# Edge phase: new schedule for the GpSimd queue's share of the softmax, and a new lag for the weighted sums and accumulations

A Trainium2 kernel in raw Bass, reviewed for correctness before it was run.

## The reference

~~~python
import numpy as np
import jax
import jax.numpy as jnp
def _softmax(x, axis=-1):
    return jax.nn.softmax(x, axis=axis)
def _gelu(x):
    return jax.nn.gelu(x, approximate=True)
def _silu(x):
    return jax.nn.silu(x)
def _sigmoid(x):
    return jax.nn.sigmoid(x)
def _layernorm(x, axis=-1, eps=1e-05):
    m = jnp.mean(x, axis=axis, keepdims=True)
    v = jnp.var(x, axis=axis, keepdims=True)
    return (x - m) / jnp.sqrt(v + eps)
def _scatter_add(tgt, idx, src, axis=0):
    return tgt.at[idx].add(src)
def _segment_sum(src, seg, n):
    return jax.ops.segment_sum(src, seg, n)
kernel_name = 'mk_gnn_ffn_d1_gnn_r8_88466e'
def setup_inputs(seed: int=0):
    np.random.seed(seed)
    _w = jnp.asarray
    def _rec_inputs():
        import jax
        import jax.numpy as jnp
        _gk = jax.random.key(seed)
        x = -8.776e-05 + 1 * jax.random.normal(jax.random.fold_in(_gk, 1), (6250, 256), jnp.float32)
        _s = jax.random.randint(jax.random.fold_in(_gk, 2), (50000,), 0, 6250, jnp.int32)
        _d = jax.random.randint(jax.random.fold_in(_gk, 3), (50000,), 0, 6250, jnp.int32)
        _loop = jnp.arange(6250, dtype=jnp.int32)
        src = jnp.concatenate([_s, _d, _loop])
        dst = jnp.concatenate([_d, _s, _loop])
        _o = jnp.argsort(dst, stable=True)
        src = src[_o]
        dst = dst[_o]
        edge_attr_256 = 2.93046e-05 + 1.00006 * jax.random.normal(jax.random.fold_in(_gk, 11), (106250, 256), jnp.float32)
        return (x, src, dst, edge_attr_256)
    x, src, dst, edge_attr_256 = _rec_inputs()
    def _L0_gnn_setup():
        import jax, jax.numpy as jnp
        import numpy as np
        N, E, D = (2500, 40000, 256)
        H, C = (8, 32)
        key = jax.random.key(seed)
        ks = jax.random.split(key, 12)
        s = 1.0 / np.sqrt(D)
        return {'x': jax.random.normal(ks[0], (N, D), jnp.float32), 'edge_index': jax.random.randint(ks[1], (2, E), 0, N, jnp.int64), 'edge_attr': jax.random.normal(ks[2], (E, D), jnp.float32), 'Wq': jax.random.normal(ks[3], (D, H * C), jnp.float32) * s, 'bq': jnp.zeros((H * C,), jnp.float32), 'Wk': jax.random.normal(ks[4], (D, H * C), jnp.float32) * s, 'bk': jnp.zeros((H * C,), jnp.float32), 'Wv': jax.random.normal(ks[5], (D, H * C), jnp.float32) * s, 'bv': jnp.zeros((H * C,), jnp.float32), 'We': jax.random.normal(ks[6], (D, H * C), jnp.float32) * s, 'Ws': jax.random.normal(ks[7], (D, H * C), jnp.float32) * s, 'bs': jnp.zeros((H * C,), jnp.float32)}
    _L0_gnn_all = _L0_gnn_setup()
    _L0_gnn_in = {k: v for k, v in _L0_gnn_all.items() if k in ('Wq', 'bq', 'Wk', 'bk', 'Wv', 'bv', 'We', 'Ws', 'bs')}
    del _L0_gnn_all
    def _L0_ffn_setup():
        import jax, jax.numpy as jnp
        import numpy as np
        D_MODEL = 256
        EXPERT_DIM = 512
        NUM_EXPERTS = 8
        TOP_K = 2
        SEQ_LEN = 256
        BATCH = 2
        key = jax.random.key(seed)
        ks = jax.random.split(key, 8)
        s = 0.02
        x = jax.random.normal(ks[0], (SEQ_LEN, BATCH, D_MODEL), dtype=jnp.float32)
        Wg = jax.random.normal(ks[1], (D_MODEL, NUM_EXPERTS), dtype=jnp.float32) * s
        bg = jax.random.normal(ks[2], (NUM_EXPERTS,), dtype=jnp.float32) * s
        bias = jnp.zeros((NUM_EXPERTS,), dtype=jnp.float32)
        W1 = jax.random.normal(ks[3], (NUM_EXPERTS, D_MODEL, EXPERT_DIM), dtype=jnp.float32) * s
        b1 = jax.random.normal(ks[4], (NUM_EXPERTS, EXPERT_DIM), dtype=jnp.float32) * s
        W2 = jax.random.normal(ks[5], (NUM_EXPERTS, EXPERT_DIM, D_MODEL), dtype=jnp.float32) * s
        b2 = jax.random.normal(ks[6], (NUM_EXPERTS, D_MODEL), dtype=jnp.float32) * s
        return {'x': x, 'Wg': Wg, 'bg': bg, 'bias': bias, 'W1': W1, 'b1': b1, 'W2': W2, 'b2': b2}
    _L0_ffn_all = _L0_ffn_setup()
    _L0_ffn_in = {k: v for k, v in _L0_ffn_all.items() if k in ('Wg', 'bg', 'bias', 'W1', 'b1', 'W2', 'b2')}
    del _L0_ffn_all
    return {'x': x, 'src': src, 'dst': dst, 'edge_attr_256': edge_attr_256, 'L0_gnn_Wq': _L0_gnn_in['Wq'], 'L0_gnn_bq': _L0_gnn_in['bq'], 'L0_gnn_Wk': _L0_gnn_in['Wk'], 'L0_gnn_bk': _L0_gnn_in['bk'], 'L0_gnn_Wv': _L0_gnn_in['Wv'], 'L0_gnn_bv': _L0_gnn_in['bv'], 'L0_gnn_We': _L0_gnn_in['We'], 'L0_gnn_Ws': _L0_gnn_in['Ws'], 'L0_gnn_bs': _L0_gnn_in['bs'], 'L0_ffn_Wg': _L0_ffn_in['Wg'], 'L0_ffn_bg': _L0_ffn_in['bg'], 'L0_ffn_bias': _L0_ffn_in['bias'], 'L0_ffn_W1': _L0_ffn_in['W1'], 'L0_ffn_b1': _L0_ffn_in['b1'], 'L0_ffn_W2': _L0_ffn_in['W2'], 'L0_ffn_b2': _L0_ffn_in['b2']}
def reference(x, src, dst, edge_attr_256, L0_gnn_Wq, L0_gnn_bq, L0_gnn_Wk, L0_gnn_bk, L0_gnn_Wv, L0_gnn_bv, L0_gnn_We, L0_gnn_Ws, L0_gnn_bs, L0_ffn_Wg, L0_ffn_bg, L0_ffn_bias, L0_ffn_W1, L0_ffn_b1, L0_ffn_W2, L0_ffn_b2):
    import jax
    import jax.numpy as jnp
    def _L0_gnn_ref(x, edge_index, edge_attr, Wq, bq, Wk, bk, Wv, bv, We, Ws, bs):
        import jax, jax.numpy as jnp
        import numpy as np
        N, E, D = (2500, 40000, 256)
        H, C = (8, 32)
        n = x.shape[0]
        src, dst = (edge_index[0], edge_index[1])
        q = (x @ Wq + bq).reshape(n, H, C)
        k = (x @ Wk + bk).reshape(n, H, C)
        v = (x @ Wv + bv).reshape(n, H, C)
        e = (edge_attr @ We).reshape(-1, H, C)
        kj = k[src] + e
        alpha = jnp.einsum('ehc,ehc->eh', q[dst], kj) / jnp.sqrt(jnp.float32(C))
        amax = jax.ops.segment_max(alpha, dst, num_segments=n)
        ea = jnp.exp(alpha - amax[dst])
        denom = jax.ops.segment_sum(ea, dst, num_segments=n)
        alpha = ea / (denom[dst] + 1e-16)
        msg = (v[src] + e) * alpha[:, :, None]
        out = jax.ops.segment_sum(msg, dst, num_segments=n)
        out = out.reshape(n, H * C) + (x @ Ws + bs)
        return out
    def _L0_ffn_ref(x, Wg, bg, bias, W1, b1, W2, b2):
        import jax, jax.numpy as jnp
        import numpy as np
        D_MODEL = 256
        EXPERT_DIM = 512
        NUM_EXPERTS = 8
        TOP_K = 2
        SEQ_LEN = 256
        BATCH = 2
        x_flat = x.reshape(-1, D_MODEL)
        gate_logits = x_flat @ Wg + bg + bias
        topk_vals, topk_idx = jax.lax.top_k(gate_logits, TOP_K)
        topk_w = jax.nn.softmax(topk_vals, axis=-1)
        combine = (jax.nn.one_hot(topk_idx, NUM_EXPERTS, dtype=x.dtype) * topk_w[..., None]).sum(axis=1)
        h = jax.nn.relu(jnp.einsum('td,edh->teh', x_flat, W1) + b1)
        y = jnp.einsum('teh,ehd->ted', h, W2) + b2
        out = jnp.einsum('ted,te->td', y, combine)
        return out.reshape(x.shape)
    edge_index = jnp.stack([src, dst])
    x = x + _L0_gnn_ref(_layernorm(x, axis=-1), edge_index, edge_attr_256, L0_gnn_Wq, L0_gnn_bq, L0_gnn_Wk, L0_gnn_bk, L0_gnn_Wv, L0_gnn_bv, L0_gnn_We, L0_gnn_Ws, L0_gnn_bs)
    x = x + _L0_ffn_ref(_layernorm(x, axis=-1)[None], L0_ffn_Wg, L0_ffn_bg, L0_ffn_bias, L0_ffn_W1, L0_ffn_b1, L0_ffn_W2, L0_ffn_b2)[0]
    return x
_drawn_inputs = setup_inputs
def setup_inputs(seed=0):
    import zlib
    import numpy as np
    out = dict(_drawn_inputs(seed))
    spreads = {'L0_gnn_bq': (0.0, 0.1),
     'L0_gnn_bk': (0.0, 2.0),
     'L0_gnn_bv': (0.0, 0.1),
     'L0_gnn_bs': (0.0, 0.1),
     'L0_ffn_bias': (0.0, 0.27)}
    factors = {'L0_ffn_bg': 6.558, 'L0_ffn_b1': 21.366, 'L0_ffn_b2': 6.105}
    for name, (base, spread) in spreads.items():
        noise = np.random.default_rng([zlib.crc32(name.encode()), seed]).standard_normal(out[name].shape)
        drawn = base * np.exp(spread * noise) if base else spread * noise
        out[name] = jnp.asarray(drawn.astype(out[name].dtype))
    for name, factor in factors.items():
        out[name] = (out[name] * factor).astype(out[name].dtype)
    return out
~~~

## The kernel before

This version passed the check below.

Parts that the change does not touch are left out, as marked.

~~~python
from contextlib import ExitStack
import concourse.bass as bass
from concourse import mybir
F32 = mybir.dt.float32
I32 = mybir.dt.int32
ALU = mybir.AluOpType
ACT = mybir.ActivationFunctionType
AX_X = mybir.AxisListType.X
P = 128
H = 8
CH = 16
BIG = 2.0 ** 100
PAD_DST = 1 << 20
LN_EPS = 1e-5
N_KV = 4
N_A = 4
N_W = 4
TOP = 2
def ceil_div(a, b):
    return -(-a // b)
def gnn_ffn(nc, x, src, dst, edge_attr, Wq, bq, Wk, bk, Wv, bv, We, Ws, bs, Wg, bg, gbias, W1, b1, W2, b2, out):
    N, D = x.shape
    E = edge_attr.shape[0]
    C = D // H
    KD = D // P
    NT = ceil_div(N, P)
    ET = ceil_div(E, P)
    NTAIL = N - (NT - 1) * P
    ETAIL = E - (ET - 1) * P
    NR = NT * P
    NCH = ceil_div(NT + ET - 1, CH)
    NCH += 1 - NCH % 2
    IT = NCH * CH
    IB = ceil_div(IT, P)
    RB = ceil_div(ET, P)
    SCALE = float(C) ** -0.5
    CP = C + 1
    UW = H * CP
    NE, _, F = W1.shape
    KF = F // P
    NB = (NR * TOP + NE * (P - 1)) // P
    assert D == 2 * P and H * C == D and 0 < ETAIL < P and NT < P
    with ExitStack() as ctx:
        def sb(name, shape, dt=F32, c=ctx):
            return c.enter_context(nc.sbuf_tensor(name, shape, dt))
        def sem(name, c=ctx):
            return c.enter_context(nc.semaphore(name))
# ... lines 48 to 76 left out
        def dram(name, shape, dt=F32):
            return nc.dram_tensor(name, shape, dt, kind="Internal").ap()
# ... lines 79 to 95 left out
        chunk_tile = sb("chunk_tile", [P, NCH])
        assert NT * NE <= IT and TOP * NT <= IT and NB <= IT
        assert 2 * NB <= IT
        take_i = src_idx[:, 0:NB]
# ... lines 100 to 116 left out
        with ExitStack() as c1:
            def sb1(name, shape, dt=F32):
                return sb(name, shape, dt, c1)
            def ps1(name, shape):
                return c1.enter_context(nc.psum_tensor(name, shape, F32))
# ... lines 122 to 183 left out
            IH = IT // 2
            assert IH <= 512
            def rows_in(b, total=IT):
                return min(P, total - b * P)
            nfl = 2 if IT % P and IT >= P else 1
            block = c1.enter_context(nc.Block())
            @block.sync
# ... lines 191 to 353 left out
        with ExitStack() as c2:
            def sb2(name, shape, dt=F32):
                return sb(name, shape, dt, c2)
            def ps2(name, shape):
                return c2.enter_context(nc.psum_tensor(name, shape, F32))
# ... lines 359 to 396 left out
                grant(act, "xnT_ready")
                act.wait_ge(s["var_ready"], 1)
                nc.scalar.activation(sd[:, :], vp[:, :], ACT.Sqrt).then_inc(s["sd_ready"], 1)
                def tile(j, par):
                    act.wait_ge(s["xn_turned"], at("xn_turned", j))
                    act.wait_ge(s["projected"], at("projected", j - 2))
                    nc.scalar.copy(xnT[par][:, :], ps_t[par][:, 0:D]).then_inc(s["xnT_ready"], 1)
                over_tiles(act, tile)
            @block.tensor
            def _(pe):
                grant(pe, "xn_turned", "projected")
                pe.wait_ge(proj_loaded, 16 * 10)
                def turn(j, par):
                    pe.wait_ge(s["xn_ready"], at("xn_ready", j))
                    pe.wait_ge(s["xnT_ready"], at("xnT_ready", j - 2))
                    for k in range(KD):
                        last = nc.tensor.transpose(ps_t[par][:, k * P:(k + 1) * P], xn[par][:, k * P:(k + 1) * P], ident[:, :])
                    last.then_inc(s["xn_turned"], 1)
                def project(j, par):
                    pe.wait_ge(s["xnT_ready"], at("xnT_ready", j))
                    pe.wait_ge(s["q_out"], at("q_out", j - 2))
                    pe.wait_ge(s["kv_out_ready"], at("kv_out_ready", j - 2))
                    pe.wait_ge(s["skip_half"], at("skip_half", j - 2))
                    for h in range(2):
                        for k in range(KD):
                            last = nc.tensor.matmul(ps_p[par][:, h * 512:(h + 1) * 512], xnT[par][:, k * P:(k + 1) * P],
                                                    w4[:, k, h * 512:(h + 1) * 512], start=(k == 0), stop=(k == KD - 1))
                    last.then_inc(s["projected"], 1)
                turn(0, 0)
                with pe.Fori(0, (NT - 1) // 2) as g:
                    turn(g * 2 + 1, 1)
                    project(g * 2, 0)
                    turn(g * 2 + 2, 0)
                    project(g * 2 + 1, 1)
                for j in range(NT - 1 - (NT - 1) % 2, NT):
                    if j + 1 < NT:
                        turn(j + 1, (j + 1) % 2)
                    project(j, j % 2)
            @block.vector
            def _(dve):
                v = nc.vector
                grant(dve, "q_out", "kv_out_ready", "skip_half", "stored0", "stored1")
                v.memset(q_sb[:, NT, :], 0.0)
                dve.wait_ge(proj_loaded, 16 * 10)
                dve.sem_inc(s["dve_pace"], 1)
                layernorm_stats(dve, over_tiles, s, flat(x_sb[:, :, :]), stat, mv, vp, sd, (r0, r1, r2, r3), rstd)
                def normalise(j, par):
                    dve.wait_ge(s["xn_turned"], at("xn_turned", j - 2))
                    v.tensor_scalar(xn[par][:, :], flat(x_sb[:, :, :])[:, bass.ds(j * D, D)], flat(mv[:, :, :])[:, bass.ds(j * 2, 1)],
                                    rstd[:, bass.ds(j, 1)], ALU.subtract, ALU.mult).then_inc(s["xn_ready"], 1)
                def evacuate(j, par):
                    dve.wait_ge(stored[par], (j - par) * 16 + 16)
                    dve.wait_ge(s["projected"], at("projected", j))
                    v.tensor_tensor(kv_out[par][:, :], ps_p[par][:, D:3 * D], b4[:, D:3 * D], ALU.add).then_inc(s["kv_out_ready"], 1)
                    v.tensor_tensor(skip_out[par][:, :], ps_p[par][:, 3 * D:4 * D], b4[:, 3 * D:4 * D], ALU.add).then_inc(s["skip_half"], 1)
                    v.tensor_tensor(flat(q_sb[:, :, :])[:, bass.ds(j * D, D)], ps_p[par][:, 0:D], b4[:, 0:D], ALU.add).then_inc(s["q_out"], 1)
                    dve.wait_ge(s["skip_half"], at("skip_half", j))
                    v.tensor_tensor(skip_out[par][:, :], skip_out[par][:, :], flat(x_sb[:, :, :])[:, bass.ds(j * D, D)],
                                    ALU.add).then_inc(s["skip_out_ready"], 1)
                normalise(0, 0)
                normalise(1, 1)
                with dve.Fori(0, (NT - 2) // 2) as g:
                    normalise(g * 2 + 2, 0)
                    evacuate(g * 2, 0)
                    normalise(g * 2 + 3, 1)
                    evacuate(g * 2 + 1, 1)
                for j in range(2 * ((NT - 2) // 2), NT):
                    if j + 2 < NT:
                        normalise(j + 2, j % 2)
                    evacuate(j, j % 2)
        c_w4.close()
        with ExitStack() as c3:
            def sb3(name, shape, dt=F32):
                return sb(name, shape, dt, c3)
            def ps3(name, shape):
                return c3.enter_context(nc.psum_tensor(name, shape, F32))
            KW = 2 * P + H
            we_sb = sb3("we_sb", [P, KD, D])
            a_ring = sb3("a_ring", [P, N_A, D])
            kv_ring = sb3("kv_ring", [P, N_KV, 2 * D])
            aT = [sb3(f"aT{i}", [P, D + P]) for i in range(2)]
            kqq = [sb3(f"kqq{i}", [P, D]) for i in range(2)]
            ve_ke = sb3("ve_ke", [P, 2 * CH + 2, UW])
            sel = sb3("sel", [P, 2, CH, P])
            alpha = [sb3(f"alpha{i}", [P, P]) for i in range(2)]
            w_ring = sb3("w_ring", [P, N_W, UW])
            idx_c = sb3("idx_c", [P, 2, CH], I32)
            apart = [sb3(f"apart{i}", [P, P]) for i in range(2)]
            run_c = [sb3(f"run_c{i}", [P, P]) for i in range(2)]
            ea = [sb3(f"ea{i}", [P, P]) for i in range(2)]
            spread_mask = sb3("spread_mask", [P, P])
            resets = sb3("resets", [P, P + 1])
            off_first = sb3("off_first", [P, P])
            off_last = sb3("off_last", [P, P])
            key_prev = sb3("key_prev", [P, 1])
            not_f = sb3("not_f", [P, KW])
            not_l = sb3("not_l", [P, KW])
            ranked = sb3("ranked", [P, KW])
            scan_f = sb3("scan_f", [P, P])
            scan_b = sb3("scan_b", [P, P])
            least1 = sb3("least1", [P, P])
            least2 = sb3("least2", [P, P])
            shifted = sb3("shifted", [P, P])
            min_f = sb3("min_f", [P, 1])
            min_l = [sb3(f"min_l{i}", [P, 1]) for i in range(2)]
            factor = sb3("factor", [P, H])
            ps_t = [ps3(f"ps_t3{i}", [P, 512]) for i in range(2)]
            ps_e = [ps3(f"ps_e{i}", [P, 512]) for i in range(2)]
            ps_u = [ps3(f"ps_u{i}", [P, 512]) for i in range(2)]
            ps_ak = ps3("ps_ak", [P, 512])
            ps_rx = ps3("ps_rx", [P, 512])
            ps_a, ps_k = ps_ak[:, 0:P], ps_ak[:, P:P + KW]
            ps_r, ps_x, ps_d = ps_rx[:, 0:KW], ps_rx[:, KW:KW + P], ps_rx[:, KW + P:KW + P + H]
            s, at, grant = counters(c3, a_turned=N_A, aT_ready=2, e_ready=2, ve_added=N_KV, kq_ready=2,
                                    alpha_ready=0, apart_ready=0, sel_ready=0, weighted=2 * CH, summed=2 * CH, acc_added=2,
                                    idx_copied=0, mask_spread=0, keyed=0, keys_apart=0, key_kept=0, offs_ready=0, resets_ready=0,
                                    scores_turned=0, scanned_f=0, scanned=0, min_spread=0, owned_f=0, owned=0, least1_ready=0,
                                    least_ready=0, shifted_ready=0, shifted_turned=1, ea_ready=0, rescaled=2, factor_ready=0,
                                    softmax_done=2, const_loaded=0, setup=0, act_pace=0, pool_pace=0, softmax_pace=0)
            a_loaded = [sem(f"a_loaded{i}", c3) for i in range(N_A)]
            kv_loaded = [sem(f"kv_loaded{i}", c3) for i in range(N_KV)]
            run_loaded = [sem(f"run_loaded{i}", c3) for i in range(2)]
            block = c3.enter_context(nc.Block())
            FIRST_WEIGH = 11
            LAG = dict(weigh=FIRST_WEIGH + N_KV,
                       sum=FIRST_WEIGH + 2,
                       add=FIRST_WEIGH + 2)
            assert max(LAG.values()) < CH
            def plan(scores=True, softmax=True, new=True, old=True, parts={}, what=None):
                out = []
                for i in range(CH):
                    if scores:
                        out.append(("score", i, 0))
                    if softmax and i in parts:
                        out.append((parts[i], i, 1))
                    k = i - LAG.get(what, 0)
                    if what and k >= 0 and new:
                        out.append((what, k, 1))
                    elif what and k < 0 and old:
                        out.append((what, k + CH, 2))
                return out
            def by_head(ap, width):
                return ap.rearrange("p (h c) -> p h c", c=width)
            def over_chunks(eng, emit, **kw):
                emit(0, 0, plan(softmax=False, new=False, old=False, **kw))
                emit(1, 1, plan(old=False, **kw))
                pairs = (NCH - 2) // 2
                with eng.Fori(0, pairs) as g:
                    emit(g * 2 + 2, 0, plan(**kw))
                    emit(g * 2 + 3, 1, plan(**kw))
                for c in range(2 + 2 * pairs, NCH):
                    emit(c, c % 2, plan(**kw))
                emit(NCH, NCH % 2, plan(scores=False, **kw))
                emit(NCH + 1, (NCH + 1) % 2, plan(scores=False, softmax=False, new=False, **kw))
            @block.sync
            def _(sp):
                sp.dma_start(we_sb[:, :, :], We.rearrange("(k p) n -> p k n", p=P)).then_inc(s["const_loaded"], 16)
                def load(c, par, steps):
                    for kind, i, back in steps:
                        if kind != "score":
                            continue
                        if i == 0:
                            sp.wait_ge(s["softmax_done"], at("softmax_done", c - 2))
                            sp.dma_start(run_c[par][:, :],
                                         run_table[bass.ds(c * CH, CH), :, :].rearrange("i h e -> (i h) e")).then_inc(run_loaded[par], 16)
                        row = sp.value_load(item_row[0:1, bass.ds(c * CH + i, 1)], min_val=0, max_val=E - P)
                        sp.wait_ge(s["a_turned"], at("a_turned", c * CH + (i - N_A)))
                        sp.dma_start(a_ring[:, i % N_A, :], edge_attr[bass.ds(row, P), :]).then_inc(a_loaded[i % N_A], 16)
                over_chunks(sp, load)
            @block.gpsimd
            def _(pool):
                g = nc.gpsimd
                grant(pool, "weighted")
                def gather(c, par, i):
                    if i == 0:
                        g.tensor_copy(idx_c[:, par, :], src_idx[:, bass.ds(c * CH, CH)]).then_inc(s["idx_copied"], 1)
                        pool.wait_ge(s["idx_copied"], at("idx_copied", c))
                        pool.sem_inc(s["pool_pace"], 1)
                    pool.wait_ge(s["ve_added"], at("ve_added", c * CH + (i - N_KV)))
                    pool.sem_inc(s["pool_pace"], 1)
                    g.indirect_dma_start(out=kv_ring[:, i % N_KV, :], out_offset=None, in_=vk_table,
                                         in_offset=bass.IndirectOffsetOnAxis(ap=idx_c[:, par, i:i + 1], axis=0)
                                         ).then_inc(kv_loaded[i % N_KV], 16)
                def weigh(c, par, i):
                    m = c * CH + i
                    if i == 0:
                        pool.wait_ge(s["ea_ready"], at("ea_ready", c))
                        pool.sem_inc(s["pool_pace"], 1)
                    pool.wait_ge(s["summed"], at("summed", m - N_W))
                    g.tensor_tensor(by_head(w_ring[:, i % N_W, :], CP), by_head(ve_ke[:, par * CH + i, :], CP),
                                    ea[par][:, i * H:(i + 1) * H][:, :, None].to_broadcast([P, H, CP]),
                                    ALU.mult).then_inc(s["weighted"], 1)
                def runs_apart(c, par):
                    run = run_c[1 - par]
                    pool.wait_ge(s["setup"], 6)
                    pool.wait_ge(run_loaded[1 - par], (c - (2 - par)) * 8 + 16)
                    pool.sem_inc(s["pool_pace"], 1)
                    pool.wait_ge(s["scanned"], at("scanned", c - 2))
                    g.tensor_tensor(resets[:, 1:P], run[:, 1:P], run[:, 0:P - 1], ALU.subtract).then_inc(s["resets_ready"], 1)
                def emit(c, par, steps):
                    held = None
                    for kind, i, back in steps + [("end", 0, 0)]:
                        if kind == "weigh":
                            weigh(c - back, (par + back) % 2, i)
                        if kind == "runs":
                            runs_apart(c, par)
                        if held is not None:
                            gather(c, par, held)
                        held = i if kind == "score" else None
                over_chunks(pool, emit, what="weigh", parts={1: "runs"})
            @block.scalar
            def _(act):
                grant(act, "aT_ready")
                def select(c, par, i):
                    act.wait_ge(s["summed"], at("summed", c * CH + (i - 2 * CH)))
                    act.sem_inc(s["act_pace"], 1)
                    nc.scalar.activation(apart[i % 2][:, :], iota_free[:, :], ACT.Abs, scale=-1.0,
                                         bias=dst_loc[:, bass.ds(c * CH + i, 1)]).then_inc(s["apart_ready"], 1)
                    act.wait_ge(s["apart_ready"], at("apart_ready", c * CH + i))
                    act.sem_inc(s["act_pace"], 1)
                    nc.scalar.activation(sel[:, par, i, :], apart[i % 2][:, :], ACT.Relu, scale=-1.0,
                                         bias=1.0).then_inc(s["sel_ready"], 1)
                AHEAD = 2
                def emit(c, par, steps):
                    for kind, i, back in steps:
                        if kind == "score":
                            if isinstance(c, int) and c == 0 and i == 0:
                                for k in range(AHEAD):
                                    select(c, par, k)
                            act.wait_ge(s["a_turned"], at("a_turned", c * CH + i))
                            act.wait_ge(s["e_ready"], at("e_ready", c * CH + (i - 2)))
                            nc.scalar.copy(aT[i % 2][:, :], ps_t[i % 2][:, 0:D + P]).then_inc(s["aT_ready"], 1)
                            if i + AHEAD < CH:
                                select(c, par, i + AHEAD)
                            elif not (isinstance(c, int) and c == NCH - 1):
                                select(c + 1, 1 - par, i + AHEAD - CH)
                        elif kind == "mask":
                            act.wait_ge(s["scores_turned"], at("scores_turned", c - 2))
                            act.sem_inc(s["act_pace"], 1)
                            nc.scalar.copy(by_head(spread_mask[:, :], H),
                                           mask[:, bass.ds((c - 1) * CH, CH)][:, :, None].to_broadcast([P, CH, H])
                                           ).then_inc(s["mask_spread"], 1)
                        elif kind == "apart":
                            run = run_c[1 - par]
                            act.wait_ge(s["keyed"], at("keyed", c - 1))
                            act.sem_inc(s["act_pace"], 1)
                            act.wait_ge(s["owned"], at("owned", c - 2))
                            act.sem_inc(s["act_pace"], 1)
                            nc.scalar.activation(not_f[:, :], ps_k, ACT.Abs, scale=-1.0, bias=run[:, 0:1])
                            nc.scalar.activation(not_l[:, :], ps_k, ACT.Abs, scale=-1.0, bias=run[:, P - 1:P]).then_inc(s["keys_apart"], 1)
                            nc.scalar.copy(key_prev[:, :], run[:, P - 1:P]).then_inc(s["key_kept"], 1)
                        elif kind == "offs":
                            run = run_c[1 - par]
                            act.wait_ge(s["least_ready"], at("least_ready", c - 2))
                            act.sem_inc(s["act_pace"], 1)
                            nc.scalar.activation(off_first[:, :], run[:, :], ACT.Abs, scale=-1.0, bias=run[:, 0:1])
                            nc.scalar.activation(off_last[:, :], run[:, :], ACT.Abs, scale=-1.0, bias=run[:, P - 1:P]
                                                 ).then_inc(s["offs_ready"], 1)
                        elif kind == "exp":
                            act.wait_ge(s["weighted"], at("weighted", (c - 2) * CH - 1))
                            act.sem_inc(s["act_pace"], 1)
                            act.wait_ge(s["shifted_turned"], at("shifted_turned", c - 1))
                            act.sem_inc(s["act_pace"], 1)
                            nc.scalar.activation(ea[1 - par][:, :], ps_x, ACT.Exp, scale=-SCALE)
                            act.wait_ge(s["rescaled"], at("rescaled", c - 2))
                            act.sem_inc(s["act_pace"], 1)
                            nc.scalar.activation(factor[:, :], ps_d, ACT.Exp, scale=carried[:, bass.ds(c - 1, 1)]
                                                 ).then_inc(s["ea_ready"], 1)
                over_chunks(act, emit, parts={0: "mask", 1: "apart", 2: "offs", 10: "exp"})
            @block.tensor
            def _(pe):
                t = nc.tensor
                grant(pe, "a_turned", "e_ready", "summed", "shifted_turned")
                pe.wait_ge(s["const_loaded"], 16)
                def turn(c, par, i):
                    pe.wait_ge(a_loaded[i % N_A], c * (16 * CH // N_A) + 16 * (i // N_A + 1))
                    pe.wait_ge(s["sel_ready"], at("sel_ready", c * CH + i))
                    pe.wait_ge(s["aT_ready"], at("aT_ready", c * CH + (i - 2)))
                    for k in range(KD):
                        t.transpose(ps_t[i % 2][:, k * P:(k + 1) * P], a_ring[:, i % N_A, k * P:(k + 1) * P], ident[:, :])
                    t.transpose(ps_t[i % 2][:, D:D + P], sel[:, par, i, :], ident[:, :]).then_inc(s["a_turned"], 1)
                def node_tile_of(c, i):
                    return pe.value_load(item_node_tile[0:1, bass.ds(c * CH + i, 1)], min_val=0, max_val=NT)
                def project(c, i, n):
                    pe.wait_ge(s["aT_ready"], at("aT_ready", c * CH + i))
                    pe.wait_ge(s["ve_added"], at("ve_added", c * CH + (i - 2)))
                    pe.wait_ge(s["kq_ready"], at("kq_ready", c * CH + (i - 2)))
                    for k in range(KD):
                        t.matmul(ps_e[i % 2][:, 0:D], aT[i % 2][:, k * P:(k + 1) * P], we_sb[:, k, :], start=(k == 0), stop=(k == KD - 1))
                    t.matmul(ps_e[i % 2][:, D:2 * D], aT[i % 2][:, D:D + P], flat(q_sb[:, :, :])[:, bass.ds(n * D, D)],
                             start=True, stop=True).then_inc(s["e_ready"], 1)
                def emit(c, par, steps):
                    n = node_tile_of(c, 0) if steps[0][0] == "score" else None
                    for kind, i, back in steps:
                        if kind == "score":
                            if isinstance(c, int) and c == 0 and i == 0:
                                turn(c, par, 0)
                            if i + 1 < CH:
                                turn(c, par, i + 1)
                            elif not (isinstance(c, int) and c == NCH - 1):
                                turn(c + 1, 1 - par, 0)
                            project(c, i, n)
                            if i + 1 < CH:
                                n = node_tile_of(c, i + 1)
                        elif kind == "keys":
                            run = run_c[1 - par]
                            pe.wait_ge(run_loaded[1 - par], (c - (2 - par)) * 8 + 16)
                            pe.wait_ge(s["shifted_ready"], at("shifted_ready", c - 2))
                            pe.wait_ge(s["key_kept"], at("key_kept", c - 2))
                            t.matmul(ps_k[:, 0:P], run[:, 0:1].to_broadcast([P, P]), ident[:, :], start=True, stop=True)
                            t.matmul(ps_k[:, P:2 * P], run[:, P - 1:P].to_broadcast([P, P]), ident[:, :], start=True, stop=True)
                            t.matmul(ps_k[:, 2 * P:KW], key_prev[:, 0:1].to_broadcast([P, P]), ident[:, P - H:P],
                                     start=True, stop=True).then_inc(s["keyed"], 1)
                        elif kind == "scores":
                            pe.wait_ge(s["alpha_ready"], at("alpha_ready", c * CH - 1))
                            pe.wait_ge(s["mask_spread"], at("mask_spread", c - 1))
                            pe.wait_ge(s["keys_apart"], at("keys_apart", c - 1))
                            t.matmul(ps_a, alpha[1 - par][:, :], nident[:, :], start=True, stop=False)
                            t.matmul(ps_a, spread_mask[:, :], ident[:, :], start=False, stop=True).then_inc(s["scores_turned"], 1)
                        elif kind == "minima":
                            pe.wait_ge(s["scanned"], at("scanned", c - 1))
                            pe.wait_ge(s["ea_ready"], at("ea_ready", c - 2))
                            t.matmul(ps_r[:, 0:P], scan_b[:, 0:1].to_broadcast([P, P]), ident[:, :], start=True, stop=True)
                            t.matmul(ps_r[:, P:2 * P], scan_f[:, P - 1:P].to_broadcast([P, P]), ident[:, :], start=True, stop=True)
                            t.matmul(ps_r[:, 2 * P:KW], min_l[par][:, 0:1].to_broadcast([P, P]), ident[:, P - H:P],
                                     start=True, stop=True).then_inc(s["min_spread"], 1)
                        elif kind == "turn_scores":
                            pe.wait_ge(s["owned"], at("owned", c - 1))
                            t.matmul(ps_d, min_f[:, 0:1].to_broadcast([P, P]), ident[:, 0:H], start=True, stop=False)
                            t.matmul(ps_d, min_l[par][:, 0:1].to_broadcast([P, P]), nident[:, P - H:P], start=False, stop=True)
                            pe.wait_ge(s["shifted_ready"], at("shifted_ready", c - 1))
                            t.transpose(ps_x, shifted[:, :], ident[:, :]).then_inc(s["shifted_turned"], 1)
                        elif kind == "sum":
                            m = (c - back) * CH + i
                            pe.wait_ge(s["weighted"], at("weighted", m))
                            pe.wait_ge(s["acc_added"], at("acc_added", m - 2))
                            t.matmul(ps_u[i % 2][:, 0:UW], sel[:, (par + back) % 2, i, :], w_ring[:, i % N_W, :],
                                     start=True, stop=True).then_inc(s["summed"], 1)
                over_chunks(pe, emit, what="sum", parts={0: "keys", 3: "scores", 6: "minima", 10: "turn_scores"})
            @block.vector
            def _(dve):
# ... lines 738 to 746 left out
                def reduce(c, par, i):
                    dve.wait_ge(s["kq_ready"], at("kq_ready", c * CH + i))
                    v.tensor_reduce(alpha[par][:, i * H:(i + 1) * H], by_head(kqq[i % 2][:, :], C), AX_X,
                                    ALU.add).then_inc(s["alpha_ready"], 1)
                def score(c, par, i, meanwhile):
                    e = ps_e[i % 2][:, 0:D]
                    kv = kv_ring[:, i % N_KV, :]
# ... lines 754 to 810 left out
                def add(c, i, n):
# ... lines 812 to 815 left out
                    v.tensor_tensor(a, a, ps_u[i % 2][:, 0:UW], ALU.add).then_inc(s["acc_added"], 1)
                def emit(c, par, steps):
                    adds = [(b, k) for kind, k, b in steps if kind == "add"]
                    places = max(1, len([1 for kind, k, b in steps if kind == "score"]))
                    tiles = []
                    def load_next(place):
                        if len(adds) > 0 and place + len(adds) >= places:
                            b, k = adds.pop(0)
                            tiles.append(node_tile_of(c - b, k))
                    for kind, i, back in steps:
                        if kind == "score":
                            score(c, par, i, lambda: load_next(i))
                        elif kind != "add":
                            softmax(c, par, kind)
                        else:
                            if not tiles:
                                load_next(CH)
                            n = tiles.pop(0)
                            if i == 0:
                                rescale(c - back, n)
                            add(c - back, i, n)
                over_chunks(dve, emit, what="add", parts={3: "scan", 4: "scan_back", 6: "own", 7: "least", 8: "shift"})
        c_soft.close()
# ... lines 839 to 842 left out
        with ExitStack() as c4:
# ... lines 844 to 849 left out
            SG = 7
            groups = [(j, min(SG, NT - j)) for j in range(0, NT, SG)]
            NGR = len(groups)
# ... lines 853 to 866 left out
            ps_t = [c4.enter_context(nc.psum_tensor(f"ps_t4{i}", [P, 512], F32)) for i in range(2)]
            ps_g = c4.enter_context(nc.psum_tensor("ps_g4", [P, 512], F32))
# ... lines 869 to 1005 left out
        with ExitStack() as c5:
# ... lines 1007 to 1039 left out
            rest = flat(acc[:, :, :])[:, TOP * NT * P:(NT + 1) * UW]
            spare, held, unused = [rest[:, i * NB:(i + 1) * NB] for i in range(3)]
            NQ = 7
            in_lo = flat(acc[:, :, :])[:, 0:TOP * NT * P].rearrange("p (c f) -> p c f", f=P)
            in_hi = sb5("in_hi", [P, NQ, NB])
            ps_held = c5.enter_context(nc.psum_tensor("ps_held", [P, 512], F32))
            be = rest[0:1, 3 * NB:4 * NB]
            ps_pre = c5.enter_context(nc.psum_tensor("ps_pre", [P, 512], F32))
            ps_tot = c5.enter_context(nc.psum_tensor("ps_tot", [P, 512], F32))
# ... lines 1049 to 1061 left out
            block = c5.enter_context(nc.Block())
            assert NT * NE <= 512 and NE == 8 and TOP * NT % NQ == 0 and NB <= 512 and TOP == 2
            assert TOP * NT * P + 4 * NB <= (NT + 1) * UW
            def against_lo(eng, q, op):
# ... lines 1066 to 1100 left out
            def _(dve):
# ... lines 1102 to 1171 left out
                dve.wait_ge(hi_used, TOP * NT)
                then(v.tensor_copy(held[:, :], ps_held[:, 0:NB]))
                v.tensor_scalar(held1[:, :], held[:, :], 1.0, 0.0, ALU.subtract, ALU.max)
                then(v.scalar_tensor_tensor(out=unused[:, :], in0=held[:, :], scalar=0.0, in1=spare[:, :], op0=ALU.is_equal, op1=ALU.mult))
                v.tensor_scalar(take_i[:, :], held1[:, :], 1, None, ALU.logical_shift_right)
                v.scalar_tensor_tensor(out=put_i[:, :], in0=unused[:, :], scalar=-1.0, in1=held[:, :], op0=ALU.add, op1=ALU.add)
        with ExitStack() as c7:
            def sb7(name, shape, dt=F32):
# ... lines 1180 to 1189 left out
            ps_t = [c7.enter_context(nc.psum_tensor(f"ps_t7{i}", [P, 512], F32)) for i in range(2)]
            ps_h = [c7.enter_context(nc.psum_tensor(f"ps_h7{i}", [P, 512], F32)) for i in range(2)]
            ps_ht = [c7.enter_context(nc.psum_tensor(f"ps_ht7{i}", [P, 512], F32)) for i in range(2)]
            ps_y = [c7.enter_context(nc.psum_tensor(f"ps_y7{i}", [P, 512], F32)) for i in range(2)]
# ... lines 1194 to 1197 left out
            block = c7.enter_context(nc.Block())
            assert F == 512 and NB >= 6
            def live(k):
                return not isinstance(k, int) or 0 <= k < NB
            def over_blocks(eng, emit):
                for b in range(4):
# ... lines 1204 to 1217 left out
            def _(pool):
# ... lines 1219 to 1228 left out
                BEHIND = 5
# ... lines 1230 to 1237 left out
            def _(act):
# ... lines 1239 to 1243 left out
                def emit(b, par):
                    if isinstance(b, int) and b == 0:
                        turned_x(0, 0)
                    if live(b + 1):
# ... lines 1248 to 1256 left out
            def _(pe):
# ... lines 1258 to 1285 left out
                def emit(b, par):
                    ex = expert_of(pe, b) if live(b) else None
                    ex_before = expert_of(pe, b - 1) if live(b - 1) else None
                    if isinstance(b, int) and b == 0:
                        turn_x(0, 0)
                        pe.wait_ge(experts_loaded, 16 * (KD + KF))
# ... lines 1292 to 1301 left out
            def _(dve):
# ... lines 1303 to 1306 left out
                def emit(b, par):
                    ex_before = expert_of(dve, b - 2) if live(b - 2) else None
                    ex = expert_of(dve, b) if live(b) else None
                    if live(b - 2):
                        dve.wait_ge(s["y_summed"], at("y_summed", b - 2))
                        if not isinstance(b, int) or b >= 4:
                            dve.wait_ge(y_stored[par], (b - par - 2) * 8)
                        v.tensor_tensor(y[par][:, :], ps_y[par][:, 0:D], b2_sb[:, bass.ds(ex_before * D, D)],
# ... lines 1315 to 1321 left out
        with ExitStack() as c8:
            NG = 4
# ... lines 1324 to 1359 left out
_INS = ["x", "src", "dst", "edge_attr_256", "L0_gnn_Wq", "L0_gnn_bq", "L0_gnn_Wk", "L0_gnn_bk", "L0_gnn_Wv", "L0_gnn_bv",
        "L0_gnn_We", "L0_gnn_Ws", "L0_gnn_bs", "L0_ffn_Wg", "L0_ffn_bg", "L0_ffn_bias", "L0_ffn_W1", "L0_ffn_b1",
        "L0_ffn_W2", "L0_ffn_b2"]
def kernel(**inputs):
# ... lines 1364 to 1369 left out
    for name in _INS:
        a = _np.ascontiguousarray(inputs[name])
        arrays[f"in_{name}"] = a
        args.append(nc.dram_tensor(f"in_{name}", a.shape, _mybir.dt.from_np(a.dtype), kind="ExternalInput").ap())
    n, d = inputs["x"].shape
    args.append(nc.dram_tensor("out_0", (n, d), F32, kind="ExternalOutput").ap())
# ... lines 1376 to 1379 left out
~~~

## The change

The change re-times the software pipeline of the edge phase. The sums on TensorE and the accumulator adds on VectorE move one item later, so they wait less for a weighting on GpSimd that has just been issued. On GpSimd, the subtraction that marks run boundaries moves behind the first three gathers of a chunk. Emissions that score no items, and so have no gathers, get the subtraction from a branch of their own.

~~~diff
--- before.py
+++ after.py
@@ -518,10 +518,10 @@
             run_loaded = [sem(f"run_loaded{i}", c3) for i in range(2)]
             block = c3.enter_context(nc.Block())
             FIRST_WEIGH = 11
             LAG = dict(weigh=FIRST_WEIGH + N_KV,
-                       sum=FIRST_WEIGH + 2,
-                       add=FIRST_WEIGH + 2)
+                       sum=FIRST_WEIGH + 3,
+                       add=FIRST_WEIGH + 3)
             assert max(LAG.values()) < CH
             def plan(scores=True, softmax=True, new=True, old=True, parts={}, what=None):
                 out = []
                 for i in range(CH):
@@ -594,15 +594,18 @@
                     pool.wait_ge(s["scanned"], at("scanned", c - 2))
                     g.tensor_tensor(resets[:, 1:P], run[:, 1:P], run[:, 0:P - 1], ALU.subtract).then_inc(s["resets_ready"], 1)
                 def emit(c, par, steps):
                     held = None
-                    for kind, i, back in steps + [("end", 0, 0)]:
+                    apart = any(kind == "runs" for kind, i, back in steps)
+                    for kind, i, back in [x for x in steps if x[0] != "runs"] + [("end", 0, 0)]:
                         if kind == "weigh":
                             weigh(c - back, (par + back) % 2, i)
-                        if kind == "runs":
-                            runs_apart(c, par)
                         if held is not None:
                             gather(c, par, held)
+                            if held == 2 and apart:
+                                runs_apart(c, par)
+                        if kind == "end" and apart and not any(x[0] == "score" for x in steps):
+                            runs_apart(c, par)
                         held = i if kind == "score" else None
                 over_chunks(pool, emit, what="weigh", parts={1: "runs"})
             @block.scalar
             def _(act):
~~~

## The check

The check is the build for the chip, then a run in the instruction-level simulator with its race detector on. The run must end, and the outputs must be finite and agree with the reference within bounds. The ways it can end:

A. it passes
B. a data race: two accesses to the same memory (SBUF, PSUM or DRAM) that nothing orders, a PSUM bank conflict among them
C. a semaphore race: a wait that different increments can meet, or an increment or clear that is not ordered with a wait and can change what the wait sees
D. deadlock or hang: instructions wait on each other for ever, whether the build finds the cycle, the simulator stops, or the run times out
E. NaN or inf turns up in an output or on the way
F. wrong values: finite, but they differ from the reference by more than the check allows
G. a read of memory that was never written or still holds another tile's data, or an access out of bounds
H. the build refuses the kernel: no space, an operand or instruction that the hardware rules do not allow, or a check of the builder such as low-precision accumulation
I. the chip stops the program with an error

## The review, before the run

**Sizes.** N = 6250 gives NT = 49 and E = 106250 gives ET = 831. There are 879 items, so NCH = 55, already odd. `over_chunks` emits c = 0, 1, a loop over 2..53, then 54, and two drains: 55 (`scores=False`) and 56 (no softmax, no new work).

**Lag 14 for sum and add.** `max(LAG.values())` is still 15, below 16.
- At step i, TensorE sums item i+2 of chunk c-2. Items 0 and 1 of chunk c-1 fall at steps 14 and 15.
- ScalarE's `select` at step i waits for exactly that item, `at("summed", c * CH + (i - 2 * CH))` with i+2. The sum follows `project(i)`, whose only wait on ScalarE is for the `aT` copy that it makes before this `select`. There is no cycle.
- `weigh` of item i+1 at GpSimd step i waits for the sum of item i-3, which TensorE reaches at step i-5. This is safe.
- `ps_u` has two banks, guarded by `acc_added` at m-2. `w_ring` is guarded by `summed` at m-4. Both waits count items and do not depend on the lag.
- `rescale` falls at step 14, after `exp` at step 10. `factor` is guarded by `rescaled` at c-2.
- In emission 1, VectorE's `load_next` has two adds and loads the first at place 14, in time.

**Steady state of `runs_apart`.** GpSimd now issues weigh 1, gather 0, weigh 2, gather 1, weigh 3, gather 2, `runs_apart`, weigh 4.
- Gather 2 needs `ve_added` of item 14 of the previous chunk. Weigh 3 needs only old sums. Neither depends on this chunk's scan, which VectorE runs at step 3.
- The overwrite of `resets` still waits for `scanned` at c-2.
- `run_c` is reloaded only after `softmax_done`, which lies downstream of the scan.
- Emission 1 has scores and no old weighs. Gather 2 is issued at the next step and the subtraction follows, so its count is right.

**First drain, c = 55.** There are no scores, so `held` never becomes 2. The subtraction is left to `if kind == "end" and apart and not any(...)`, after every weigh of the emission. Those are items 1..15 of chunk 53, and then item 0 of chunk 54 from `("weigh", 0, 1)` at i = 15.
- That last weigh executes `pool.wait_ge(s["ea_ready"], at("ea_ready", c))` for chunk 54.
- `ea_ready` for chunk 54 comes from ScalarE's `exp` in this same emission. `exp` waits for `shifted_turned`, which needs `owned` and `shifted_ready`. Those come from VectorE's scans of chunk 54.
- The scans read `resets`. VectorE's wait is in lines left out, but `resets_ready` has no other plausible consumer, and the earlier version could not have been race-free without that wait.
- GpSimd has raised `resets_ready` 54 times (emissions 1..54), and the scan of chunk 54 needs the 55th. That increment sits behind a weigh that needs the scan's result, so the wait closes on itself.

The queues stop even before that weigh.
- VectorE's emission 55 adds items 2, 3 and 4 of chunk 53, then meets `scan` at step 3, ahead of add 5.
- TensorE sums 5 and 6, then sum 7 waits for `acc_added` of item 5.
- GpSimd weighs up to item 10. Weigh 11 then waits for `summed` of item 7.
- ScalarE can pass `mask` and `apart`, but `exp` has no input.

No DMA or other engine can supply the missing increment. The earlier version issued `runs` at i = 1, behind weigh 1 only, so it had no such cycle.

**Other failure kinds.** No shape, dtype, PSUM layout or arithmetic changes. The moved instruction keeps its own waits, so a race or an unwritten read before c = 55 is unlikely.

The place that deserves the least trust is the `"end"` branch in GpSimd's `emit`.

Chances: A 3%, B 2%, C 1%, D 91%, E 0.5%, F 1%, G 0.5%, H 0.5%, I 0.5%.

Forecast: D.

## The result

The version deadlocked.

~~~text
DeadlockException: Deadlock detected!
simulate(): machine quiescent with 14 timeline(s) still parked — deadlock:
  core 0 I-2899: parked on SemWait { wait: SyncWait { sync_type: semaphore, id: 147, ant_name: Some("summed"), wait_mode: sem_ge_imm, wait_value: Some(888), wait_reg: None }, receive_overhead_ns: 35 }
  core 0 I-2901: parked on DeviceAcquire { device: Engine { engine: Pool, component: WAIT_STAGE }, role: OTHER, parts: DeviceParts { mask: 65535, mode: 0 } }
  core 0 I-2903: parked on DeviceAcquire { device: Engine { engine: Pool, component: WAIT_STAGE }, role: OTHER, parts: DeviceParts { mask: 65535, mode: 0 } }
  core 0 I-2905: parked on DeviceAcquire { device: Engine { engine: Pool, component: WAIT_STAGE }, role: OTHER, parts: DeviceParts { mask: 65535, mode: 0 } }
  core 0 I-2907: parked on DeviceAcquire { device: Engine { engine: Pool, component: WAIT_STAGE }, role: OTHER, parts: DeviceParts { mask: 65535, mode: 0 } }
  core 0 I-2909: parked on DeviceAcquire { device: Engine { engine: Pool, component: WAIT_STAGE }, role: OTHER, parts: DeviceParts { mask: 65535, mode: 0 } }
  core 0 I-4034: parked on SemWait { wait: SyncWait { sync_type: semaphore, id: 165, ant_name: Some("shifted_turned"), wait_mode: sem_ge_imm, wait_value: Some(56), wait_reg: None }, receive_overhead_ns: 4 }
  core 0 I-6853: parked on DeviceAcquire { device: Engine { engine: PE, component: WAIT_STAGE }, role: OTHER, parts: DeviceParts { mask: 65535, mode: 0 } }
  core 0 I-6853: parked on SemWait { wait: SyncWait { sync_type: semaphore, id: 148, ant_name: Some("acc_added"), wait_mode: sem_ge_imm, wait_value: Some(856), wait_reg: None }, receive_overhead_ns: 29 }
  core 0 I-6855: parked on DeviceAcquire { device: Engine { engine: PE, component: WAIT_STAGE }, role: OTHER, parts: DeviceParts { mask: 65535, mode: 0 } }
  core 0 I-8954: parked on SemWait { wait: SyncWait { sync_type: semaphore, id: 155, ant_name: Some("resets_ready"), wait_mode: sem_ge_imm, wait_value: Some(55), wait_reg: None }, receive_overhead_ns: 11 }
  core 0 I-9478: parked on SemWait { wait: SyncWait { sync_type: semaphore, id: 97, ant_name: Some("barrier_Pool_Activation_PE_DVE_SP_release"), wait_mode: sem_ge_imm, wait_value: Some(1), wait_reg: None }, receive_overhead_ns: 0 }
  Core 0: PE waits for DVE, DVE waits for PL, PL waits for PE.
  The program has branches, so an instruction said to be still to come may never run.
[cut]
~~~

## The repair

A later version passed the same check. Against the failing version:

~~~diff
--- before.py
+++ after.py
@@ -590,27 +590,27 @@
                     run = run_c[1 - par]
                     pool.wait_ge(s["setup"], 6)
                     pool.wait_ge(run_loaded[1 - par], (c - (2 - par)) * 8 + 16)
                     pool.sem_inc(s["pool_pace"], 1)
                     pool.wait_ge(s["scanned"], at("scanned", c - 2))
                     g.tensor_tensor(resets[:, 1:P], run[:, 1:P], run[:, 0:P - 1], ALU.subtract).then_inc(s["resets_ready"], 1)
                 def emit(c, par, steps):
                     held = None
                     apart = any(kind == "runs" for kind, i, back in steps)
+                    if apart and not any(kind == "score" for kind, i, back in steps):
+                        runs_apart(c, par)
                     for kind, i, back in [x for x in steps if x[0] != "runs"] + [("end", 0, 0)]:
                         if kind == "weigh":
                             weigh(c - back, (par + back) % 2, i)
                         if held is not None:
                             gather(c, par, held)
                             if held == 2 and apart:
                                 runs_apart(c, par)
-                        if kind == "end" and apart and not any(x[0] == "score" for x in steps):
-                            runs_apart(c, par)
                         held = i if kind == "score" else None
                 over_chunks(pool, emit, what="weigh", parts={1: "runs"})
             @block.scalar
             def _(act):
                 grant(act, "aT_ready")
                 def select(c, par, i):
                     act.wait_ge(s["summed"], at("summed", c * CH + (i - 2 * CH)))
                     act.sem_inc(s["act_pace"], 1)
                     nc.scalar.activation(apart[i % 2][:, :], iota_free[:, :], ACT.Abs, scale=-1.0,
~~~

## Which parts matter

Each of these was run through the same check:

- only the part of the repair at lines 599 to 599 (from `for kind, i, back in [x for x in steps if x[0] != "runs"] + [("end", 0`) of the failing version: passed the check
- only the part of the repair at lines 606 to 607 (from `if kind == "end" and apart and not any(x[0] == "score" for x in steps)`) of the failing version: deadlocked, as before

## Why

**The fault.** In the first drain emission, c = 55, the run-boundary subtraction is issued after every weigh of that emission. Two changed lines put it there. The loop drops the "runs" step with `[x for x in steps if x[0] != "runs"]`. The scoreless case is then served by `if kind == "end" and apart and not any(x[0] == "score" for x in steps):`.

**The missing count.** With NCH = 55, GpSimd issues `runs_apart` once in each of emissions 1..54, so `resets_ready` stands at 54. The 55th increment belongs to emission 55.

**Code order in emission 55.**
- VectorE adds items 2, 3 and 4 of chunk 53, then reaches "scan" at step 3, ahead of add 5. The trace shows a wait for `resets_ready` at 55. The wait's own line is left out, but the value is exactly the missing increment.
- TensorE sums item 2 at step 0 and reaches sum 7 at step 5. Item 7 is m = 848 + 7 = 855, and it waits for `acc_added` of m - 2 = 853, which is item 5. With the grant of 2 that is 853 + 1 + 2 = 856, the printed value. VectorE has reached only item 4, a count of 855.
- GpSimd weighs item 1 at step 0 and item 11 at step 10. Item 11 is m = 859 and waits for `summed` of m - 4 = 855. With the grant of 32 that is 888, the printed value. The subtraction stands later in this queue, at "end".
- ScalarE is parked at `exp`, waiting for `shifted_turned` at 54 + 1 + 1 = 56. TensorE supplies that at step 10, behind the sum at which it has stopped.

So GpSimd waits for sum 7 on TensorE. TensorE waits for add 5 on VectorE, which stands behind the scan. The scan waits for the subtraction, which stands behind weigh 11 on GpSimd. This is the tool's "PE waits for DVE, DVE waits for PL, PL waits for PE."

A second cycle lies behind the first. The last weigh of the emission, item 0 of chunk 54, waits for `ea_ready` of chunk 54. That comes only after the scan of chunk 54, which needs the same subtraction.

**The repair.** The inserted lines `if apart and not any(kind == "score" for kind, i, back in steps):` and `runs_apart(c, par)` issue the subtraction before any weigh of a scoreless emission. Its own waits concern only setup, the loaded run and the scan of chunk 53, all supplied before the blocked steps. VectorE can then scan and go on to add 5. This removes the cycle itself. The emission has no gathers, so none is delayed.

The part runs decide which lines matter. The insertion alone passed. Removing the "end" branch alone deadlocked, since then nothing supplies the 55th increment.

With the insertion alone, the old branch issues the subtraction a second time. That is harmless by the code. It comes after the weigh that waits for `ea_ready` of chunk 54, hence after the scan, and no later emission scans. Deleting the branch therefore only removes redundant work.

**What is not enough to cause it.** The repair keeps `sum=FIRST_WEIGH + 3` and `add=FIRST_WEIGH + 3` and passes, and it also keeps the placement behind gather 2 in emissions that score. Neither causes the deadlock alone.

**Not settled.** The moved "end" branch with the old lag was not run. The second cycle does not depend on the lag, so the code says it would also hang. The trace is cut, so not every parked entry is accounted for.

## On a chip

The same hang would be expected on a chip: the missing increment sits in GpSimd's in-order instruction stream behind a wait that depends on it, so the run would end in a timeout. This rests on the code's order and on the Trainium skill, whose "PSUM — Partial Sum Buffer" page calls the GpSimd queue strict FIFO and whose "Debugging Trainium Hangs" page lists unsatisfiable semaphore waits as a cause of hangs; it was not run on a chip.

## The review in hindsight

The review was right, in the letter and in the place. The deciding step was to leave the steady state, which is safe, and expand the plan for c = 55. There the review saw that "`held` never becomes 2" and that the subtraction falls "after every weigh of the emission". It then counted 54 increments against a need for 55.

Its second step, "The queues stop even before that weigh", matches the trace in detail. Weigh 11 is the wait for `summed` at 888, sum 7 is the wait for `acc_added` at 856, and the scan is the wait for `resets_ready` at 55.

The consumer of `resets_ready` lay in lines left out. The review said so and argued from the earlier version's need for such a wait, and the trace confirmed it. No real flaw stands out.

## What to carry to other kernels

When an instruction is moved within one engine's stream of a software pipeline, expand the schedule separately for the prologue, the steady loop and each drain emission. A place that is safe where scores and gathers exist says nothing about an emission that has none. For each moved increment, list the waits now ahead of it on its own queue and follow each to its producer. If any producer needs that increment, directly or through waits on other queues, the queue blocks itself. Here the first drain emission failed while the steady placement was kept in the repair, and moving the increment ahead of those waits was enough to pass.
